# A change to a kernel

A Trainium2 kernel in raw Bass. Each change is traced through the code before it is run; then its result is given, and at the end why.

## The inputs

From the reference program:

~~~python
kernel_name = 'mk_seq_preln_d1_jaxref_r2_fae7c4'
~~~

The reference program's inputs, by name, type and shape:

~~~text
L0_attn_x: float32 [8, 2048, 512]
L0_attn_in_proj_w: float32 [512, 1536]
L0_attn_in_proj_b: float32 [1536]
L0_attn_short_w: float32 [512, 1, 3]
L0_attn_short_b: float32 [512]
L0_attn_fw1: float32 [1, 64]
L0_attn_fb1: float32 [64]
L0_attn_fw2: float32 [64, 128]
L0_attn_fb2: float32 [128]
L0_attn_fw3: float32 [128, 1024]
L0_attn_fb3: float32 [1024]
L0_attn_out_w: float32 [512, 512]
L0_attn_out_b: float32 [512]
L0_ffn_W: float32 [32, 512, 512]
L0_ffn_b: float32 [32, 512]
L0_ffn_ids: int32 [8]
L0_ffn_weights: float32 [8]
~~~

## The kernel

This version passes the check below. Parts that the changes do not touch are left out, as marked.

~~~python
from contextlib import ExitStack
import numpy as np
import concourse.bass as bass
from concourse import mybir
F32 = mybir.dt.float32
F32R = mybir.dt.float32r
I32 = mybir.dt.int32
ALU = mybir.AluOpType
ACT = mybir.ActivationFunctionType
P = 128
B = 8
L = 2048
C = 512
CT = C // P
N1H = P
N2 = L // N1H
N = 2 * L
SLOTS = P
ROWS = 2 * SLOTS
KG = 4
GROUPS = SLOTS // KG
GB = B + 1
# ... lines 23 to 26 left out
def stage_matrices():
    n1 = np.arange(N1H)[:, None, None]
    n2 = np.arange(N2)[None, :, None]
    k1 = np.arange(SLOTS)[None, None, :]
    n = n1 * N2 + n2
    ang = 2 * np.pi * ((n * k1) % N) / N
    sign = np.where(n1[:, :, 0] % 2 == 0, 1.0, -1.0)
    s1 = np.zeros((N1H, N2, SLOTS, 2))
    s1[..., 0] = np.cos(ang)
    s1[..., 1] = -np.sin(ang)
    s1[:, :, 0, 0] = 1.0
    s1[:, :, 0, 1] = sign
    s1x = np.zeros((1, SLOTS, 2))
    ax = 2 * np.pi * (((N - 1) * np.arange(SLOTS)) % N) / N
    s1x[0, :, 0] = np.cos(ax)
    s1x[0, :, 1] = -np.sin(ax)
    s1x[0, 0] = [1.0, -1.0]
    s4 = np.zeros((SLOTS, 2, N2, N1H))
    a4 = ang.transpose(2, 1, 0)
    s4[:, 0] = 2 * np.cos(a4) / N
    s4[:, 1] = -2 * np.sin(a4) / N
    s4[0, 0] = 1.0 / N
    s4[0, 1] = sign.T / N
    m = np.arange(N2)
    a = 2 * np.pi * ((m[:, None] * m[None, :]) % N2) / N2
    c, s = np.cos(a), np.sin(a)
    fwd = np.zeros((2, N2, 2, N2))
    fwd[0, :, 0], fwd[1, :, 0] = c, s
    fwd[0, :, 1], fwd[1, :, 1] = -s, c
    inv = np.zeros((2, N2, 2, N2))
    inv[0, :, 0], inv[1, :, 0] = c, -s
    inv[0, :, 1], inv[1, :, 1] = s, c
    half = N2 // 2
    fsp = np.zeros((2, N2, 2, N2))
    isp = np.zeros((2, N2, 2, N2))
    fsp[0, :, 0, 0] = 1.0
    fsp[0, :, 1, 0] = (-1.0) ** m
    isp[0, 0, 0, :] = 1.0
    isp[1, 0, 0, :] = (-1.0) ** m
    for k in range(1, half):
        fsp[0, :, 0, k], fsp[0, :, 1, k] = c[:, k], -s[:, k]
        isp[0, k, 0, :], isp[1, k, 0, :] = 2 * c[:, k], -2 * s[:, k]
    for k in range(half):
        b = 2 * np.pi * m * (k + 0.5) / N2
        fsp[1, :, 0, half + k], fsp[1, :, 1, half + k] = np.cos(b), -np.sin(b)
        isp[0, half + k, 1, :], isp[1, half + k, 1, :] = 2 * np.cos(b), -2 * np.sin(b)
    def same(f):
        out = np.zeros_like(f)
        out[:, :, 0] = out[:, :, 1] = f[:, :, 0]
# ... lines 76 to 105 stand in the diff
        for stage, lag in stages:
            t = s - lag
            if t >= tiles and not last:
                stage(i + 1, t - tiles)
            elif 0 <= t < tiles:
                stage(i, t)
    for s in range(fill):
        step(0, s, False)
    def one_pass(i, last):
        for s in range(fill, tiles + fill):
            step(i, s, last)
    one_pass(0, False)
    with eng.Fori(1, outer - 1) as i:
        one_pass(i, False)
    one_pass(outer - 1, True)
def old(b, t, n):
    return not (isinstance(b, int) and b * N2 + t < n)
def hyena_adapter_kernel(nc, x, in_w, in_b, short_w, short_b, fw1, fb1, fw2, fb2, fw3, fb3,
                         out_w, out_b, w_ad, b_ad, ids, weights, consts, out):
    ctx = ExitStack()
    spec1 = nc.dram_tensor("spec1", [GB, ROWS * N2, C], F32, kind="Internal").ap()
    spec3 = nc.dram_tensor("spec3", [B, ROWS * N2, C], F32, kind="Internal").ap()
    gate_t = nc.dram_tensor("gate_t", [B, N2, P, C], F32, kind="Internal").ap()
    first_v = nc.dram_tensor("first_v", [B, C], F32, kind="Internal").ap()
    edge_f = nc.dram_tensor("edge_f", [2, P, N2 * C], F32, kind="Internal").ap()
    ad_wt = nc.dram_tensor("ad_wt", [P, CT * C], F32, kind="Internal").ap()
    ad_bias = nc.dram_tensor("ad_bias", [P, C], F32, kind="Internal").ap()
    def sem(name):
        return ctx.enter_context(nc.semaphore(name))
    def mm3(pe, out_ps, w_hi, w_lo, d_hi, d_lo, first, last):
        pe.matmul(out_ps, w_hi, d_hi, start=first, stop=False)
        pe.matmul(out_ps, w_hi, d_lo, start=False, stop=False)
        return pe.matmul(out_ps, w_lo, d_hi, start=False, stop=last)
    def prep():
        with ExitStack() as st:
            def sb(name, shape, dt=F32):
                return st.enter_context(nc.sbuf_tensor(name, shape, dt))
            def ps(name):
                return st.enter_context(nc.psum_tensor(name, [P, C], F32))
# ... lines 145 to 165 left out
            s1 = sb("ps1", [P, N2, ROWS])
            s1x = sb("ps1x", [1, ROWS])
# ... lines 168 to 181 left out
            pA = [ps("pA0"), ps("pA1")]
            pB = [ps("pB0"), ps("pB1")]
# ... lines 184 to 207 left out
            block = st.enter_context(nc.Block())
            LOADS = 15 * 16
            @block.sync
            def _(sp):
# ... lines 212 to 225 left out
                sp.dma_start(s1[:], consts["s1"]).then_inc(loaded, 16)
                sp.dma_start(s1x[:], consts["s1x"]).then_inc(loaded, 16)
# ... lines 228 to 235 left out
                for n2 in range(N2):
                    sp.wait_ge(s1_out, 2 * n2 + 2)
                    for j in range(2):
                        sp.dma_start(spec1[B].rearrange("(j p n) c -> n p j c", j=2, n=N2)[n2][:, j, :],
# ... lines 240 to 246 left out
            @block.gpsimd
            def _(pool):
                pool.memset(ones[:], 1.0).then_inc(zeroed, 1)
                pool.memset(inside[:], 1.0).then_inc(zeroed, 1)
                pool.wait_ge(zeroed, 2)
                pool.memset(inside[:, 0:1], 0.0).then_inc(zeroed, 1)
                pool.memset(inside[:, LP - 1:LP], 0.0).then_inc(zeroed, 1)
                pool.memset(h2[:, 0:1], 0.0).then_inc(zeroed, 1)
                pool.memset(h2[:, LP - 1:LP], 0.0).then_inc(zeroed, 1)
                pool.memset(ht[:, L:L + 1], 0.0).then_inc(zeroed, 1)
                for ct in range(CT):
                    pool.wait_ge(edge_done, 2 * ct + 2)
                    for q, buf in ((0, edge), (1, edge2)):
                        pool.dma_start(edge_f[q].rearrange("p (n c r) -> c p n r", n=N2, c=CT)[ct], buf[:]).then_inc(edge_stored, 16)
                    pool.wait_ge(edge_stored, 32 * (ct + 1))
            @block.scalar
            def _(act):
                act.wait_ge(loaded, LOADS)
                act.activation(h1[:], pos[:], ACT.Gelu, bias=b1c[:], scale=w1c[:]).then_inc(h1_done, 1)
                for q in range(L // C):
                    act.wait_ge(h2_ps, q + 1)
                    act.activation(h2[:, 1 + q * C:1 + (q + 1) * C], pA[q % 2][:], ACT.Gelu, bias=b2c[:]).then_inc(h2_done, 1)
                for e in range(N2 + 2):
                    act.wait_ge(H_ps, e + 1)
                    act.activation(H[:, e, :], pA[e % 2][:], ACT.Copy).then_inc(H_done, 1)
                for ct in range(CT):
                    if ct >= 1:
                        act.wait_ge(edge_done, 2 * ct)
                    for q in range(L // C):
                        act.wait_ge(ht_ps, ct * (L // C) + q + 1)
                        act.activation(ht[:, q * C:(q + 1) * C], pA[q % 2][:], ACT.Identity,
                                       bias=b3c[:, ct:ct + 1]).then_inc(ht_done, 1)
                for n2 in range(N2):
                    for j in range(2):
                        act.wait_ge(s1_ps, 2 * n2 + j + 1)
                        if n2 >= 1:
                            act.wait_ge(s1_stored, 32 * n2)
                        act.activation(s1o[:, j, :], pB[j][:], ACT.Copy).then_inc(s1_out, 1)
            @block.tensor
            def _(pe):
# ... lines 287 to 295 left out
                for e in range(N2 + 2):
                    if e >= 2:
                        pe.wait_ge(H_done, e - 1)
                    cols = slice(e, e + (N1H - 1) * N2 + 1, N2)
# ... lines 300 to 310 left out
                for n2 in range(N2):
                    edge_row = n2 == N2 - 1
                    for j in range(2):
                        if n2 >= 1:
                            pe.wait_ge(s1_out, 2 * n2 + j - 1)
                        mm = pe.matmul(pB[j][:], s1[:, n2, j * P:(j + 1) * P], g[:, n2, :], start=True, stop=not edge_row)
                        if edge_row:
                            mm = pe.matmul(pB[j][:], s1x[:, j * P:(j + 1) * P], g_before[:], start=False, stop=True)
# ... lines 319 to 328 left out
            @block.vector
            def _(dve):
# ... lines 331 to 336 left out
                dve.tensor_tensor(g_before[:], H[0:1, 1, :], tap[0:1, 2, :], ALU.mult).then_inc(g_done, 1)
                for n2 in range(N2):
                    dve.tensor_tensor(g[:, n2, :], H[:, n2, :], tap[:, 0, :], ALU.mult).then_inc(tap_step, 1)
                    for w in (1, 2):
                        dve.tensor_tensor(gx[:, w - 1, :], H[:, n2 + w, :], tap[:, w, :], ALU.mult).then_inc(tap_step, 1)
                    steps += 3
                    for w in (1, 2):
                        dve.wait_ge(tap_step, steps)
                        last = dve.tensor_tensor(g[:, n2, :], g[:, n2, :], gx[:, w - 1, :], ALU.add)
# ... lines 346 to 349 left out
                for ct in range(CT):
# ... lines 351 to 354 left out
                    dve.tensor_tensor_scan(cum[:], ones[:], ht[:, 0:L], 0.0, ALU.mult, ALU.add).then_inc(cum_done, 1)
                    dve.tensor_scalar(edge[:], ht[:, 1:L + 1].rearrange("p (r n) -> p n r", n=N2), tapc[:, ct, 2:3], -1.0,
                                      ALU.mult, ALU.mult).then_inc(edge_done, 1)
                    dve.wait_ge(cum_done, ct + 1)
                    dve.tensor_scalar(edge2[:], cum[:].rearrange("p (r n) -> p n r", n=N2), sbc[:, ct:ct + 1], None,
                                      ALU.mult).then_inc(edge_done, 1)
                for k in range(NIDS):
                    dve.wait_ge(w_in, 32 * (k + 1))
                    if k == 0:
                        dve.tensor_scalar(wsum[:], wload[:], wgt[:, 0:1], None, ALU.mult).then_inc(w_used, 1)
                        dve.tensor_scalar(bsum[:], bload[:], wgt[:, 0:1], None, ALU.mult).then_inc(w_used, 1)
                        continue
                    dve.wait_ge(w_used, 2 * k)
                    dve.scalar_tensor_tensor(wsum[:], wload[:], wgt[:, k:k + 1], wsum[:], ALU.mult, ALU.add).then_inc(w_used, 1)
                    dve.scalar_tensor_tensor(bsum[:], bload[:], wgt[:, k:k + 1], bsum[:], ALU.mult, ALU.add).then_inc(w_used, 1)
# ... lines 370 to 372 left out
    def front():
        with ExitStack() as st:
            def sb(name, shape, dt=F32):
                return st.enter_context(nc.sbuf_tensor(name, shape, dt))
            def ps(name):
                return st.enter_context(nc.psum_tensor(name, [P, C], F32))
            s1h = sb("s1h", [P, N2, ROWS], F32R)
            s1l = sb("s1l", [P, N2, ROWS], F32R)
# ... lines 381 to 405 left out
            psT = [ps("psT0"), ps("psT1")]
            psV = [ps("psV0"), ps("psV1")]
            psS = [ps("psS0"), ps("psS1")]
            psX = [ps("psX0"), ps("psX1")]
# ... lines 410 to 416 left out
            x_in = [sem(f"f_x_in{i}") for i in range(2)]
# ... lines 418 to 438 left out
            block = st.enter_context(nc.Block())
# ... lines 440 to 444 left out
            @block.sync
            def _(sp):
# ... lines 447 to 454 left out
                sp.dma_start(raw[:, 0:N2 * ROWS], consts["s1"].rearrange("p n r -> p (n r)")).then_inc(w_in, 16)
                def load_x(b, t):
# ... lines 457 to 460 left out
                    sp.dma_start(xg[:, slot], x[b].rearrange("(p n) c -> p n c", n=N2)[:, t:t + SUB, :]).then_inc(x_in[slot], 16)
                def store(b, t):
# ... lines 463 to 472 left out
                                     s1o[:, slot, j]).then_inc(s_stored[slot], 16)
                def store_x2(b, t):
                    if t % SUB != SUB - 1:
                        return
                    slot = (t // SUB) % 2
                    sp.wait_ge(x2_out, tile_no(b, t) + 1)
# ... lines 479 to 485 stand in the diff
                sp.wait_ge(v0_out, 16 * B)
            @block.scalar
            def _(act):
                wraw = raw[:, 0:CT * 3 * C].rearrange("p (k c w) -> p k c w", k=CT, w=3)
                act.wait_ge(w_in, 16 * CT)
                act.activation(wvh[:], wraw[:, :, :, 0], ACT.Copy).then_inc(hi_split, 1)
                act.activation(wgh[:], wraw[:, :, :, 2], ACT.Copy).then_inc(hi_split, 1)
                act.wait_ge(w_in, 16 * (CT + 1))
                act.activation(s1h[:].rearrange("p n r -> p (n r)"), raw[:, 0:N2 * ROWS], ACT.Copy).then_inc(hi_split, 1)
                act.wait_ge(small_in, 48)
                def norm(b, t):
# ... lines 497 to 504 left out
                def nt_high(b, t):
# ... lines 506 to 509 left out
                    act.activation(nth[:, g, :, (t % SUB) * P:(t % SUB + 1) * P],
                                   psT[t % 2][:].rearrange("p (k r) -> p k r", k=CT), ACT.Copy).then_inc(nt_hi, 1)
                def v_high(b, t):
# ... lines 513 to 515 left out
                    act.activation(vh[:, t % 2], v[:, t % 2], ACT.Copy).then_inc(v_hi, 1)
                def s_copy(b, t):
                    slot = (t // SUB) % 2
                    act.wait_ge(s_ps, 2 * tile_no(b, t) + 1)
                    if t % SUB == 0 and old(b, t, 2 * SUB):
                        act.wait_ge(s_stored[slot], 32 * (b * (Q // 2) + t // (2 * SUB)))
                    act.activation(s1o[:, slot, 0, t % SUB], psS[0][:], ACT.Copy).then_inc(s_out0, 1)
                def x2_copy(b, t):
                    slot, ct = (t // SUB) % 2, t % SUB
                    act.wait_ge(x2_ps, tile_no(b, t) + 1)
                    if ct == 0 and old(b, t, 2 * SUB):
# ... lines 527 to 533 stand in the diff
                pool.memset(eps[:], EPS).then_inc(power_set, 1)
                pool.memset(minus[:], -1.0).then_inc(power_set, 1)
                pool.wait_ge(w_split, 3)
                pool.wait_ge(power_set, 3)
                def scalars(b, t):
                    if t % SUB:
                        return
                    slot = (t // SUB) % 2
                    n = group_no(b, t)
                    pool.wait_ge(mv_done, (n + 1) * SUB)
                    if old(b, t, 2 * SUB):
                        pool.wait_ge(xn_done, (n - 1) * SUB)
                    pool.tensor_tensor(rstd[:, slot], mv[:, slot, :, 1], eps[:], ALU.add).then_inc(pow_step, 1)
                    pool.tensor_tensor(shift[:, slot], mv[:, slot, :, 0], minus[:], ALU.mult).then_inc(pow_step, 1)
                    pool.wait_ge(pow_step, 3 * n + 2)
                    pool.tensor_tensor(rstd[:, slot], rstd[:, slot], power[:], ALU.pow).then_inc(pow_step, 1)
                    pool.wait_ge(pow_step, 3 * n + 3)
                    pool.tensor_tensor(shift[:, slot], shift[:, slot], rstd[:, slot], ALU.mult).then_inc(norm_ready, 1)
# ... lines 552 to 558 stand in the diff
                pe.wait_ge(small_in, 48)
                def turn(b, t):
                    pe.wait_ge(xn_done, tile_no(b, t) + 1)
                    if old(b, t, 2):
                        pe.wait_ge(nt_lo, tile_no(b, t) - 1)
                    for kt in range(CT):
                        mm = pe.transpose(psT[t % 2][:, kt * P:(kt + 1) * P], xn[:, t % 2, kt * P:(kt + 1) * P], ident[:])
                    mm.then_inc(t_ps, 1)
                def project_v(b, t):
# ... lines 568 to 576 left out
                def project_x2(b, t):
# ... lines 578 to 583 left out
                    mm.then_inc(x2_ps, 1)
                def stage1(b, t):
                    pe.wait_ge(v_lo, tile_no(b, t) + 1)
                    for j in range(2):
                        if old(b, t, 1):
                            pe.wait_ge((s_out0, s_out1)[j], tile_no(b, t))
# ... lines 590 to 596 stand in the diff
                dve.wait_ge(hi_split, 2)
                dve.tensor_tensor(wvl[:], wraw[:, :, :, 0], wvh[:].bitcast(F32), ALU.subtract).then_inc(w_split, 1)
                dve.tensor_tensor(wgl[:], wraw[:, :, :, 2], wgh[:].bitcast(F32), ALU.subtract).then_inc(w_split, 1)
                dve.wait_ge(hi_split, 3)
                dve.tensor_tensor(s1l[:].rearrange("p n r -> p (n r)"), raw[:, 0:N2 * ROWS],
                                  s1h[:].rearrange("p n r -> p (n r)").bitcast(F32), ALU.subtract).then_inc(w_split, 1)
# ... lines 603 to 605 left out
                def moments(b, t):
# ... lines 607 to 610 left out
                    dve.wait_ge(x_in[slot], 16 * (b * (Q // 2) + t // (2 * SUB) + 1))
# ... lines 612 to 619 left out
                def nt_low(b, t):
# ... lines 621 to 627 left out
                def v_bias(b, t):
# ... lines 629 to 631 left out
                    if t == 2:
                        dve.wait_ge(v0_out, 16 * (b + 1))
                    dve.tensor_tensor(v[:, t % 2], psV[t % 2][:], bvr, ALU.add).then_inc(v_done, 1)
                def s_copy(b, t):
                    slot = (t // SUB) % 2
                    dve.wait_ge(s_ps, 2 * tile_no(b, t) + 2)
# ... lines 638 to 654 stand in the diff
            psW = [ps("m_psW0"), ps("m_psW1")]
            small_in = sem("m_small_in")
            x_in = [sem(f"m_x_in{i}") for i in range(2)]
# ... lines 658 to 663 stand in the diff
            stored = [sem(f"m_stored{i}") for i in range(2)]
            block = st.enter_context(nc.Block())
            T = 2 * GB
            def group(i, t):
                return i * 2 + t // GB
            def data_no(i, t):
# ... lines 670 to 676 stand in the diff
            def _(sp):
                sp.dma_start(mats[:], consts["mid"]).then_inc(small_in, 16)
                def load(i, t):
                    if t % GB:
                        return
                    par = t // GB
                    if not early(i, t):
                        sp.wait_ge(z_ps, (group(i, t) - 1) * B)
                    sp.dma_start(xin[:, par], spec1.rearrange("b (g p) c -> g p b c", p=P)[group(i, t)]
                                 if isinstance(i, int) else
                                 spec1.rearrange("b (g p) c -> g p b c", p=P)[bass.ds(group(i, t), 1)].rearrange(
                                     "g p b c -> (g p) b c")).then_inc(x_in[par], 16)
                def store(i, t):
                    if t % GB != GB - 1:
                        return
                    par = t // GB
                    sp.wait_ge(w_out, data_no(i, t) + 1)
                    sp.dma_start(spec3.rearrange("b (g p) c -> g p b c", p=P)[group(i, t)]
                                 if isinstance(i, int) else
                                 spec3.rearrange("b (g p) c -> g p b c", p=P)[bass.ds(group(i, t), 1)].rearrange(
                                     "g p b c -> (g p) b c"), wo[:, par]).then_inc(stored[par], 16)
                pipelined(sp, GROUPS // 2, T, [(load, 0), (store, 2)])
                for par in range(2):
                    sp.wait_ge(stored[par], 16 * GROUPS // 2)
            @block.tensor
            def _(pe):
                pe.wait_ge(small_in, 16)
                def stage2(i, t):
                    par = t // GB
                    if t % GB == 0:
                        pe.wait_ge(x_in[par], 16 * (i + 1))
                        if not early(i, t, 1):
                            pe.wait_ge(f_done, 2 * group(i, t))
                        for m in (1, 2):
                            pe.matmul(psF[m - 1][:], kind(m, i, t), xin[:, par, B, :], start=True, stop=True).then_inc(f_ps, 1)
# ... lines 712 to 718 stand in the diff
                    if t % GB == 0:
# ... lines 720 to 731 stand in the diff
                    if t % GB:
                        return
                    par = t // GB
# ... lines 735 to 742 stand in the diff
                    par, b = t // GB, t % GB - 1
                    act.wait_ge(w_ps, data_no(i, t) + 1)
# ... lines 745 to 754 stand in the diff
                    n = data_no(i, t)
                    dve.wait_ge(z_ps, n + 1)
# ... lines 757 to 766 stand in the diff
                return st.enter_context(nc.sbuf_tensor(name, shape, dt))
            def ps(name):
                return st.enter_context(nc.psum_tensor(name, [P, C], F32))
            s4 = sb("b_s4", [P, 2, N2, P])
            woh = sb("woh", [P, CT, C], F32R)
            wol = sb("wol", [P, CT, C], F32R)
# ... lines 773 to 776 left out
            v0 = sb("b_v0", [P, CT, B])
            bor = sb("bor", [P, C])
            bfr = sb("bfr", [P, C])
            ident = sb("b_ident", [P, P])
            D = 4
            fin = sb("b_fin", [P, 2, 2, C])
            gin = sb("b_gin", [P, 2, CT, P])
            xin = sb("b_xin", [P, D, C])
# ... lines 785 to 801 left out
            psC = [ps("b_psC0"), ps("b_psC1")]
            psO = [ps("b_psO0"), ps("b_psO1")]
            psT = [ps("b_psT0"), ps("b_psT1")]
            psF = [ps("b_psF0"), ps("b_psF1")]
# ... lines 806 to 814 left out
            x_in = [sem(f"b_x_in{i}") for i in range(D)]
            corr_step = sem("b_corr_step")
            corr_done = sem("b_corr_done")
            xb_done = sem("b_xb_done")
# ... lines 819 to 837 left out
            block = st.enter_context(nc.Block())
            def no(b, t):
                return b * N2 + t
            @block.sync
            def _(sp):
                sp.dma_start(s4[:], consts["s4"].rearrange("(j p) n r -> p j n r", p=P)).then_inc(small_in, 16)
                for q in range(2):
                    sp.dma_start(edge[:, q], edge_f[q].rearrange("p (n c) -> p n c", n=N2)).then_inc(small_in, 16)
                with nc.allow_non_contiguous_dma(reason="4096 words, once"):
                    for ct in range(CT):
                        sp.dma_start(v0[:, ct], first_v.rearrange("b (c p) -> c p b", p=P)[ct]).then_inc(small_in, 16)
                sp.dma_start(bor[:], out_b.rearrange("(a c) -> a c", a=1).partition_broadcast(P)).then_inc(small_in, 16)
                sp.dma_start(bfr[:], ad_bias).then_inc(small_in, 16)
                sp.dma_start(ident[:], consts["ident"]).then_inc(small_in, 16)
                sp.dma_start(raw[:], out_w.rearrange("(k p) c -> p k c", p=P)).then_inc(raw_in, 16)
                sp.wait_ge(lo_split, 1)
                sp.dma_start(raw[:], ad_wt.rearrange("p (k c) -> p k c", k=CT)).then_inc(raw_in, 16)
                def load_conv(b, t):
                    if old(b, t, 2):
                        sp.wait_ge(c_ps, no(b, t) - 1)
                    sp.dma_start(fin[:, t % 2], spec3[b].rearrange("(j p n) c -> n p j c", j=2, n=N2)[t]).then_inc(f_in[t % 2], 16)
                def load_gate(b, t):
                    if old(b, t, 2):
                        sp.wait_ge(o_done, no(b, t) - 1)
                    sp.dma_start(gin[:, t % 2], gate_t[b, t].rearrange("p (c r) -> p c r", c=CT)).then_inc(g_in[t % 2], 16)
                def load_x(b, t):
                    if old(b, t, D):
                        sp.wait_ge(y_done, no(b, t) - D + 1)
                    sp.dma_start(xin[:, t % D], x[b].rearrange("(p n) c -> n p c", n=N2)[t]).then_inc(x_in[t % D], 16)
                pipelined(sp, B, N2, [(load_conv, 0), (load_gate, 0), (load_x, 0)])
            @block.gpsimd
            def _(pool):
# ... lines 870 to 874 left out
                def scalars(b, t):
# ... lines 876 to 879 left out
                    pool.tensor_tensor(r, mv[:, 1:2], eps[:], ALU.add).then_inc(pow_step, 1)
                    pool.tensor_tensor(m, mv[:, 0:1], minus[:], ALU.mult).then_inc(pow_step, 1)
# ... lines 882 to 884 left out
                    pool.tensor_tensor(m, m, r, ALU.mult).then_inc(norm_ready, 1)
                def correct(b, t):
                    if old(b, t, 2):
                        pool.wait_ge(o_done, no(b, t) - 1)
                    pool.sem_inc(passed_pool, 1)
                    v0b = v0[:, :, b:b + 1] if isinstance(b, int) else v0[:, :, bass.ds(b, 1)]
                    pool.tensor_tensor(corr[:, t % 2].rearrange("p (c r) -> p c r", c=CT),
                                       edge[:, 0, t].rearrange("p (c r) -> p c r", c=CT),
# ... lines 893 to 907 stand in the diff
                act.activation(woh[:], raw[:], ACT.Copy).then_inc(hi_split, 1)
                act.wait_ge(raw_in, 32)
                act.activation(wfh[:], raw[:], ACT.Copy).then_inc(hi_split, 1)
                def o_high(b, t):
                    act.wait_ge(o_done, no(b, t) + 1)
                    if old(b, t, 2):
                        act.wait_ge(o_ps, no(b, t) - 1)
                    act.activation(oh[:, t % 2], o[:], ACT.Copy).then_inc(o_hi, 1)
                def norm(b, t):
                    act.wait_ge(norm_ready, no(b, t) + 1)
                    if old(b, t, 2):
                        act.wait_ge(t_ps, no(b, t) - 1)
                    act.activation(z[:, t % 2], y[:, t % 2], ACT.Identity, bias=shift[:, t % 2:t % 2 + 1],
                                   scale=rstd[:, t % 2:t % 2 + 1]).then_inc(z_done, 1)
                def z_high(b, t):
                    act.wait_ge(t_ps, no(b, t) + 1)
                    if old(b, t, 2):
                        act.wait_ge(ff_ps, no(b, t) - 1)
                    act.activation(zh[:, t % 2], psT[t % 2][:], ACT.Copy).then_inc(z_hi, 1)
# ... lines 927 to 933 stand in the diff
            def _(pe):
                pe.wait_ge(small_in, 16 * 10)
                pe.wait_ge(lo_split, 2)
                def conv(b, t):
                    pe.wait_ge(f_in[t % 2], 16 * (b * (N2 // 2) + t // 2 + 1))
                    if old(b, t, 2):
                        pe.wait_ge(a_done, no(b, t) - 1)
                    for ct in range(CT):
                        for j in range(2):
                            mm = pe.matmul(psC[t % 2][:, ct * P:(ct + 1) * P], fin[:, t % 2, j, ct * P:(ct + 1) * P],
                                           s4[:, j, t, :], start=(j == 0), stop=(j == 1))
                    mm.then_inc(c_ps, 1)
                def project(b, t):
# ... lines 947 to 953 left out
                def turn(b, t):
# ... lines 955 to 959 left out
                    mm.then_inc(t_ps, 1)
                def adapt(b, t):
                    pe.wait_ge(z_lo, no(b, t) + 1)
                    if old(b, t, 2):
                        pe.wait_ge(res_done, no(b, t) - 1)
                    for ct in range(CT):
# ... lines 966 to 977 stand in the diff
                    dve.tensor_tensor(corr[:, t % 2], psC[t % 2][:], corr[:, t % 2], ALU.add).then_inc(a_done, 1)
                    dve.wait_ge(a_done, no(b, t) + 1)
                    dve.wait_ge(g_in[t % 2], 16 * (b * (N2 // 2) + t // 2 + 1))
                    if old(b, t, 1):
                        dve.wait_ge(o_lo, no(b, t))
                    dve.tensor_tensor(o[:], corr[:, t % 2], gin[:, t % 2].rearrange("p c r -> p (c r)"),
                                      ALU.mult).then_inc(o_done, 1)
                def o_low(b, t):
                    dve.wait_ge(o_hi, no(b, t) + 1)
                    dve.tensor_tensor(ol[:, t % 2], o[:], oh[:, t % 2].bitcast(F32), ALU.subtract).then_inc(o_lo, 1)
                def residual(b, t):
                    dve.wait_ge(o_ps, no(b, t) + 1)
                    dve.wait_ge(xb_done, no(b, t) + 1)
# ... lines 991 to 993 left out
                    dve.tensor_tensor(y[:, t % 2], psO[t % 2][:], xin[:, t % D], ALU.add).then_inc(y_done, 1)
# ... lines 995 to 1001 left out
                def z_low(b, t):
                    dve.wait_ge(z_hi, no(b, t) + 1)
                    dve.tensor_tensor(zl[:, t % 2], psT[t % 2][:], zh[:, t % 2].bitcast(F32), ALU.subtract).then_inc(z_lo, 1)
                def finish(b, t):
                    dve.wait_ge(ff_ps, no(b, t) + 1)
                    dve.wait_ge(yb_done, no(b, t) + 1)
# ... lines 1008 to 1014 stand in the diff
    back()
_INS = ['L0_attn_x', 'L0_attn_in_proj_w', 'L0_attn_in_proj_b', 'L0_attn_short_w', 'L0_attn_short_b', 'L0_attn_fw1',
        'L0_attn_fb1', 'L0_attn_fw2', 'L0_attn_fb2', 'L0_attn_fw3', 'L0_attn_fb3', 'L0_attn_out_w', 'L0_attn_out_b',
        'L0_ffn_W', 'L0_ffn_b', 'L0_ffn_ids', 'L0_ffn_weights']
def kernel(**inputs):
    import concourse.bacc as _bacc
# ... lines 1021 to 1023 left out
    for name in _INS:
        a = np.ascontiguousarray(inputs[name])
        arrays[f"in_{name}_dram"] = a
        args.append(nc.dram_tensor(f"in_{name}_dram", a.shape, mybir.dt.from_np(a.dtype), kind="ExternalInput").ap())
    for name, a in stage_matrices().items():
        a = np.ascontiguousarray(a)
        arrays[f"const_{name}_dram"] = a
        consts[name] = nc.dram_tensor(f"const_{name}_dram", a.shape, mybir.dt.from_np(a.dtype), kind="ExternalInput").ap()
    out = nc.dram_tensor("out_0_dram", (B, L, C), F32, kind="ExternalOutput").ap()
# ... lines 1033 to 1035 left out
~~~

## The check

Each version is built for the chip and then run in the instruction-level simulator with its race detector on. The run must end, and the outputs must be finite and agree with the reference within bounds. A version can fail by a data race, a semaphore race, a deadlock, NaN or inf, wrong values, a read of memory that it has not written, or a refusal by the build. The simulator fills memory that was never written with NaN and refuses most reads of bytes that still belong to an earlier tile.

## Change 1, to the kernel above

~~~diff
--- before.py
+++ after.py
@@ -76,30 +76,30 @@
         return out
     def cross(f):
         out = np.zeros_like(f)
-        out[:, :, 0] = out[:, :, 1] = f[:, :, 1]
-        return out
-    def turned(f):
-        out = np.zeros_like(f)
-        out[0], out[1] = f[1], -f[0]
+        out[:, :, 0], out[:, :, 1] = -f[:, :, 1], f[:, :, 1]
         return out
     same_sp, cross_sp = same(fsp), cross(fsp)
     same_sp[:, :, 1, 0] = fsp[:, :, 1, 0]
     cross_sp[:, :, :, 0] = 0.0
     def tile(first, rest):
-        out = np.zeros((KG, 2 * N2, KG, 2 * N2))
+        out = np.zeros((2, KG, N2, 2, KG, N2))
         for g in range(KG):
-            out[g, :, g, :] = (first if g == 0 else rest).reshape(2 * N2, 2 * N2)
+            out[:, g, :, :, g, :] = first if g == 0 else rest
         return out.reshape(P, P)
-    kinds = [(fwd, fsp), (same(fwd), same_sp), (cross(fwd), cross_sp), (inv, isp), (turned(inv), turned(isp))]
+    kinds = [(fwd, fsp), (same(fwd), same_sp), (cross(fwd), cross_sp), (inv, isp)]
     mid = np.stack([tile(sp, g) for g, sp in kinds] + [tile(g, g) for g, sp in kinds], axis=1)
     return {
         "pos": np.linspace(0.0, 1.0, L).astype(np.float32).reshape(1, L),
-        "s1": s1.reshape(N1H, N2, ROWS).astype(np.float32),
-        "s1x": s1x.reshape(1, ROWS).astype(np.float32),
-        "s4": s4.reshape(ROWS, N2, N1H).astype(np.float32),
+        "s1": in_groups(s1.reshape(N1H, N2, ROWS), 2).astype(np.float32),
+        "s1x": in_groups(s1x.reshape(1, ROWS), 1).astype(np.float32),
+        "s4": in_groups(s4.reshape(ROWS, N2, N1H), 0).astype(np.float32),
         "mid": mid.astype(np.float32),
         "ident": np.eye(P, dtype=np.float32),
     }
+def in_groups(a, axis):
+    shape = a.shape
+    a = a.reshape(shape[:axis] + (GROUPS, KG, 2) + shape[axis + 1:])
+    return np.ascontiguousarray(a.swapaxes(axis + 1, axis + 2)).reshape(shape)
 def pipelined(eng, outer, tiles, stages):
     fill = max(lag for _, lag in stages)
     def step(i, s, last):
@@ -479,7 +479,7 @@
                     sp.sem_inc(passed_sp, 1)
                     sp.dma_start(gate_t[b].rearrange("n p c -> p n c")[:, t - SUB + 1:t + 1, :],
                                  gto[:, slot].rearrange("p n c r -> p n (c r)")).then_inc(x2_stored[slot], 16)
-                pipelined(sp, B, N2, [(load_x, 0), (store, 6), (store_x2, 8)])
+                pipelined(sp, B, N2, [(load_x, 0), (store, 8), (store_x2, 10)])
                 for slot in range(2):
                     sp.wait_ge(s_stored[slot], 16 * 2 * B * Q // 2)
                     sp.wait_ge(x2_stored[slot], 16 * B * Q // 2)
@@ -527,7 +527,7 @@
                         act.wait_ge(x2_stored[slot], 16 * (b * (Q // 2) + t // (2 * SUB)))
                     act.activation(gto[:, slot, :, ct, :], psX[ct % 2][:].rearrange("p (n r) -> p n r", n=SUB),
                                    ACT.Identity, bias=bgc[:, ct:ct + 1]).then_inc(x2_out, 1)
-                pipelined(act, B, N2, [(norm, 0), (nt_high, 0), (v_high, 1), (x2_copy, 4), (s_copy, 2)])
+                pipelined(act, B, N2, [(nt_high, 2), (v_high, 3), (norm, 1), (x2_copy, 6), (s_copy, 4)])
             @block.gpsimd
             def _(pool):
                 pool.memset(power[:], -0.5).then_inc(power_set, 1)
@@ -552,7 +552,7 @@
                 def v_low(b, t):
                     pool.wait_ge(v_hi, tile_no(b, t) + 1)
                     pool.tensor_tensor(vl[:, t % 2], v[:, t % 2], vh[:, t % 2].bitcast(F32), ALU.subtract).then_inc(v_lo, 1)
-                pipelined(pool, B, N2, [(scalars, 0), (v_low, 1)])
+                pipelined(pool, B, N2, [(scalars, 0), (v_low, 3)])
             @block.tensor
             def _(pe):
                 pe.wait_ge(w_split, 3)
@@ -590,7 +590,7 @@
                         mm = mm3(pe, psS[j][:], s1h[:, t, j * P:(j + 1) * P], s1l[:, t, j * P:(j + 1) * P],
                                  vh[:, t % 2], vl[:, t % 2], True, True)
                         mm.then_inc(s_ps, 1)
-                pipelined(pe, B, N2, [(turn, 0), (project_v, 1), (project_x2, 4), (stage1, 2)])
+                pipelined(pe, B, N2, [(turn, 2), (project_v, 3), (project_x2, 6), (stage1, 4)])
             @block.vector
             def _(dve):
                 wraw = raw[:, 0:CT * 3 * C].rearrange("p (k c w) -> p k c w", k=CT, w=3)
@@ -638,17 +638,20 @@
                     if t % SUB == 0 and old(b, t, 2 * SUB):
                         dve.wait_ge(s_stored[slot], 32 * (b * (Q // 2) + t // (2 * SUB)))
                     dve.tensor_copy(s1o[:, slot, 1, t % SUB], psS[1][:]).then_inc(s_out1, 1)
-                pipelined(dve, B, N2, [(moments, 0), (nt_low, 0), (v_bias, 1), (s_copy, 2)])
+                pipelined(dve, B, N2, [(nt_low, 2), (v_bias, 3), (moments, 0), (s_copy, 4)])
     def middle():
         with ExitStack() as st:
             def sb(name, shape, dt=F32):
                 return st.enter_context(nc.sbuf_tensor(name, shape, dt))
             def ps(name):
                 return st.enter_context(nc.psum_tensor(name, [P, C], F32))
-            mats = sb("mats", [P, 10, P])
+            mats = sb("mats", [P, 8, P])
             xin = sb("m_xin", [P, 2, GB, C])
             spec = sb("m_spec", [P, 2, 2, C])
-            u = sb("m_u", [P, 2, 2, C])
+            zs = sb("m_zs", [P, 2, C])
+            m1 = sb("m_m1", [P, 2, C])
+            m2 = sb("m_m2", [P, 2, C])
+            u = sb("m_u", [P, 2, C])
             wo = sb("m_wo", [P, 2, B, C])
             psZ = [ps("m_psZ0"), ps("m_psZ1")]
             psF = [ps("m_psF0"), ps("m_psF1")]
@@ -658,6 +661,9 @@
             f_ps = sem("m_f_ps")
             f_done = sem("m_f_done")
             z_ps = sem("m_z_ps")
+            zs_done = sem("m_zs_done")
+            m1_done = sem("m_m1_done")
+            m2_done = sem("m_m2_done")
             u_done = sem("m_u_done")
             w_ps = sem("m_w_ps")
             w_out = sem("m_w_out")
@@ -670,7 +676,7 @@
                 return group(i, t) * B + t % GB - 1
             def kind(m, i, t):
                 first = isinstance(i, int) and i == 0 and t < GB
-                return mats[:, m if first else m + 5, :]
+                return mats[:, m if first else m + 4, :]
             def early(i, t, first_groups=2):
                 return isinstance(i, int) and i == 0 and t // GB < first_groups
             @block.sync
@@ -712,7 +718,8 @@
                         return
                     n = data_no(i, t)
                     if not (early(i, t, 1) and t < 3):
-                        pe.wait_ge(u_done, 2 * (n - 1))
+                        pe.wait_ge(m1_done, n - 1)
+                        pe.wait_ge(zs_done, 2 * (n - 1))
                     pe.matmul(psZ[(t % GB - 1) % 2][:], kind(0, i, t), xin[:, par, t % GB - 1, :],
                               start=True, stop=True).then_inc(z_ps, 1)
                 def stage3(i, t):
@@ -720,12 +727,11 @@
                         return
                     n = data_no(i, t)
                     k = (t % GB - 1) % 2
-                    pe.wait_ge(u_done, 2 * n + 2)
+                    pe.wait_ge(u_done, n + 1)
                     if not (early(i, t, 1) and t < 3):
                         pe.wait_ge(w_out, n - 1)
-                    pe.matmul(psW[k][:], kind(3, i, t), u[:, k, 0, :], start=True, stop=False)
-                    pe.matmul(psW[k][:], kind(4, i, t), u[:, k, 1, :], start=False, stop=True).then_inc(w_ps, 1)
-                pipelined(pe, GROUPS // 2, T, [(stage2, 0), (stage3, 1)])
+                    pe.matmul(psW[k][:], kind(3, i, t), u[:, k, :], start=True, stop=True).then_inc(w_ps, 1)
+                pipelined(pe, GROUPS // 2, T, [(stage2, 0), (stage3, 3)])
             @block.scalar
             def _(act):
                 def spectrum(i, t):
@@ -735,8 +741,18 @@
                     for m in range(2):
                         act.wait_ge(f_ps, 2 * group(i, t) + m + 1)
                         if m == 0 and not early(i, t):
-                            act.wait_ge(u_done, 2 * (group(i, t) - 1) * B)
+                            act.wait_ge(u_done, (group(i, t) - 1) * B)
                         act.activation(spec[:, par, m, :], psF[m][:], ACT.Copy).then_inc(f_done, 1)
+                def swap(i, t):
+                    if t % GB == 0:
+                        return
+                    k = (t % GB - 1) % 2
+                    act.wait_ge(z_ps, data_no(i, t) + 1)
+                    if not (early(i, t, 1) and t < 3):
+                        act.wait_ge(m2_done, data_no(i, t) - 1)
+                    for half in range(2):
+                        act.activation(zs[(1 - half) * 64:(2 - half) * 64, k, :], psZ[k][half * 64:(half + 1) * 64, :],
+                                       ACT.Copy).then_inc(zs_done, 1)
                 def out_copy(i, t):
                     if t % GB == 0:
                         return
@@ -745,10 +761,24 @@
                     if b == 0 and not early(i, t):
                         act.wait_ge(stored[par], 16 * i)
                     act.activation(wo[:, par, b, :], psW[b % 2][:], ACT.Copy).then_inc(w_out, 1)
-                pipelined(act, GROUPS // 2, T, [(spectrum, 0), (out_copy, 1)])
+                pipelined(act, GROUPS // 2, T, [(spectrum, 0), (swap, 0), (out_copy, 3)])
+            @block.gpsimd
+            def _(pool):
+                def cross_part(i, t):
+                    if t % GB == 0:
+                        return
+                    par, b = t // GB, t % GB - 1
+                    n = data_no(i, t)
+                    if b == 0:
+                        pool.wait_ge(f_done, 2 * group(i, t) + 2)
+                    if not (early(i, t, 1) and b < 2):
+                        pool.wait_ge(u_done, n - 1)
+                    pool.wait_ge(zs_done, 2 * n + 2)
+                    pool.tensor_tensor(m2[:, b % 2, :], zs[:, b % 2, :], spec[:, par, 1, :], ALU.mult).then_inc(m2_done, 1)
+                pipelined(pool, GROUPS // 2, T, [(cross_part, 0)])
             @block.vector
             def _(dve):
-                def product(i, t):
+                def same_part(i, t):
                     if t % GB == 0:
                         return
                     par, b = t // GB, t % GB - 1
@@ -757,10 +787,19 @@
                     if b == 0:
                         dve.wait_ge(f_done, 2 * group(i, t) + 2)
                     if not (early(i, t, 1) and b < 2):
+                        dve.wait_ge(u_done, n - 1)
+                    dve.tensor_tensor(m1[:, b % 2, :], psZ[b % 2][:], spec[:, par, 0, :], ALU.mult).then_inc(m1_done, 1)
+                def product(i, t):
+                    if t % GB == 0:
+                        return
+                    b = t % GB - 1
+                    n = data_no(i, t)
+                    dve.wait_ge(m1_done, n + 1)
+                    dve.wait_ge(m2_done, n + 1)
+                    if not (early(i, t, 1) and b < 2):
                         dve.wait_ge(w_ps, n - 1)
-                    for m in range(2):
-                        dve.tensor_tensor(u[:, b % 2, m, :], psZ[b % 2][:], spec[:, par, m, :], ALU.mult).then_inc(u_done, 1)
-                pipelined(dve, GROUPS // 2, T, [(product, 0)])
+                    dve.tensor_tensor(u[:, b % 2, :], m1[:, b % 2, :], m2[:, b % 2, :], ALU.add).then_inc(u_done, 1)
+                pipelined(dve, GROUPS // 2, T, [(same_part, 0), (product, 1)])
     def back():
         with ExitStack() as st:
             def sb(name, shape, dt=F32):
@@ -893,15 +932,12 @@
                                        v0b.to_broadcast([P, CT, P]), ALU.mult).then_inc(corr_step, 1)
                     pool.wait_ge(corr_step, no(b, t) + 1)
                     pool.tensor_tensor(corr[:, t % 2], corr[:, t % 2], edge[:, 1, t], ALU.add).then_inc(corr_done, 1)
-                def bias_x(b, t):
-                    pool.wait_ge(x_in[t % D], 16 * (b * (N2 // D) + t // D + 1))
-                    pool.tensor_tensor(xin[:, t % D], xin[:, t % D], bor[:], ALU.add).then_inc(xb_done, 1)
                 def bias_y(b, t):
                     pool.wait_ge(y_done, no(b, t) + 1)
                     if old(b, t, 2):
                         pool.wait_ge(res_done, no(b, t) - 1)
                     pool.tensor_tensor(yb[:, t % 2], y[:, t % 2], bfr[:], ALU.add).then_inc(yb_done, 1)
-                pipelined(pool, B, N2, [(scalars, 1), (correct, 0), (bias_x, 0), (bias_y, 1)])
+                pipelined(pool, B, N2, [(scalars, 2), (bias_y, 2), (correct, 0)])
             @block.scalar
             def _(act):
                 act.wait_ge(raw_in, 16)
@@ -927,7 +963,7 @@
                 def store(b, t):
                     act.wait_ge(res_done, no(b, t) + 1)
                     act.dma_start(out[b].rearrange("(p n) c -> n p c", n=N2)[t], res[:, t % 2]).then_inc(out_stored[t % 2], 16)
-                pipelined(act, B, N2, [(norm, 1), (o_high, 0), (z_high, 1), (store, 3)])
+                pipelined(act, B, N2, [(o_high, 1), (norm, 2), (z_high, 3), (store, 5)])
                 for i in range(2):
                     act.wait_ge(out_stored[i], 16 * B * N2 // 2)
             @block.tensor
@@ -966,12 +1002,15 @@
                         mm = mm3(pe, psF[t % 2][:], zh[:, t % 2, ct * P:(ct + 1) * P], zl[:, t % 2, ct * P:(ct + 1) * P],
                                  wfh[:, ct], wfl[:, ct], ct == 0, ct == CT - 1)
                     mm.then_inc(ff_ps, 1)
-                pipelined(pe, B, N2, [(project, 1), (conv, 0), (adapt, 2), (turn, 1)])
+                pipelined(pe, B, N2, [(conv, 1), (project, 2), (turn, 3), (adapt, 4)])
             @block.vector
             def _(dve):
                 for k, (hi, lo) in enumerate(((woh, wol), (wfh, wfl))):
                     dve.wait_ge(hi_split, k + 1)
                     dve.tensor_tensor(lo[:], raw[:], hi[:].bitcast(F32), ALU.subtract).then_inc(lo_split, 1)
+                def bias_x(b, t):
+                    dve.wait_ge(x_in[t % D], 16 * (b * (N2 // D) + t // D + 1))
+                    dve.tensor_tensor(xin[:, t % D], xin[:, t % D], bor[:], ALU.add).then_inc(xb_done, 1)
                 def gate(b, t):
                     dve.wait_ge(corr_done, no(b, t) + 1)
                     dve.wait_ge(c_ps, no(b, t) + 1)
@@ -1008,7 +1047,7 @@
                     if old(b, t, 2):
                         dve.wait_ge(out_stored[t % 2], 16 * (b * (N2 // 2) + t // 2))
                     dve.tensor_tensor(res[:, t % 2], psF[t % 2][:], yb[:, t % 2], ALU.add).then_inc(res_done, 1)
-                pipelined(dve, B, N2, [(residual, 1), (gate, 0), (o_low, 0), (finish, 2), (z_low, 1)])
+                pipelined(dve, B, N2, [(bias_x, 0), (gate, 1), (o_low, 1), (residual, 2), (z_low, 3), (finish, 4)])
     prep()
     front()
     middle()
~~~

### Trace

**Step 1. Hunks in order.**
- Constants: `cross` now gives (-Im, Im), `turned` is gone, `tile` goes part-major, `mid` shrinks to 8 matrices, and `in_groups` reorders rows of `s1`, `s1x`, `s4`.
- Front: SP, ACT, pool, PE and DVE get new lags and list orders; no buffer changes.
- Middle: `mats` has 8 entries; `zs`, `m1`, `m2` are new and `u` loses an axis. New semaphores are `zs_done`, `m1_done`, `m2_done`. ACT gains `swap` (reads `psZ`), pool gains `cross_part`, DVE is split into `same_part` and `product`, and stage3 is one matmul at lag 3.
- Back: `bias_x` moves from pool to DVE (touches `xin`, `bor`, `x_in`, `xb_done`); all lags change except those of SP.

**Step 2. Do the row order and the matrices still agree?** The old row was slot*2+part. `in_groups` splits 256 into (32, 4, 2) and swaps the last two, so row = group*8 + part*4 + kg. With N2 = 16 inside, a group's partition is part*64 + kg*16 + n2. `out[:, g, :, :, g, :]` of shape (2,16,2,16) in (2,4,16,2,4,16) matches. `s4` is reordered on axis 0 in the same way, and spec3 keeps the row order. Closed.

**Step 3. Is the product right?** m1 = (zr·fr, zi·fr). `zs` holds (zi, zr), because half 0 goes to 64..127 and half 1 to 0..63. m2 = (-zi·fi, zr·fi). The sum is the complex product, so `inv` alone suffices. For slot 0 of group 0, `cross_sp[:, :, :, 0] = 0.0` and `same_sp[:, :, 1, 0]` keep two real products. `kind` uses m and m+4 with m in 0..3, which fits 8. The arithmetic holds.

**Step 4. Does the front deadlock?** `scalars(0)` waits `mv_done` >= 4. In the old order `nt_low(0)` followed `moments(0)` in step 0 and depended on that count through `norm`, so `moments(0)` must supply the whole group. New: at DVE step 2, `nt_low(0)` needs ACT `nt_high(0)` (step 2), PE `turn(0)` (step 2), ACT `norm(0)` (step 1) and pool `scalars(0)` (step 0). At step 8 `moments(8)` follows `nt_low(6)`, which needs `norm(6)` of group 1, ready since DVE step 4. Pool `v_low(s-3)` needs `v_high` at ACT step s and `v_bias` at DVE step s, while `scalars(s)` before it needs DVE `moments(s)`; `v_bias(s-3)` does not need that `scalars`. Stores kept a distance of 4 from their copies: 8 against 4, 10 against 6. No cycle appears. The waits in the hidden part of `moments` and `load_x` cannot be checked.

**Step 5. Middle counts.** n = 0: z_ps 1, zs_done 2, m1_done 1, m2_done 1, u_done 1, w_ps 1. For n = 2, stage2 waits `m1_done` 1 and `zs_done` 2, so both readers of `psZ[0]` are finished. `cross_part` n = 2 waits `u_done` 1, so m2[0] has been consumed; `same_part` does likewise. `swap` n = 2 waits `m2_done` 1. `product` waits `w_ps` n-1. `spectrum` for group 2 waits `u_done` 8, which covers group 0's reads of spec on both engines. Last n = 255: stage3 waits 256, and 256 products are made. PE step t+3 needs u(t) from DVE step t+1; no cycle. Pool's operands `zs`, `spec`, `m2` are all SBUF, hence legal there.

**Step 6. Can ACT and DVE meet on `psZ`?** `swap` waits `z_ps` n+1 and reads `psZ[k]`. `same_part` waits `dve.wait_ge(z_ps, n + 1)` and reads all of `psZ[b % 2]`, the same bank. No semaphore orders one against the other; `zs_done` and `m1_done` go to PE and pool only. The Trainium skill's PSUM page states that a ScalarE read against a VectorE read in one bank and quadrant raises PSUM_COLLISION. Both start on the same increment, so overlap is likely. Whether the detector counts read against read is not shown. This is a real fault on the chip.

**Step 7. Back schedule: is there a cycle?** Pool step t runs `scalars(t-2)`, `bias_y(t-2)`, `correct(t)`. `bias_y(t-2)` waits for `finish(t-4)` at DVE step t. DVE step t needs only `correct(t-1)` for `gate(t-1)`, and `finish(t-4)` needs `bias_y(t-4)` from pool step t-2 and PE `adapt(t-4)` at step t. `z_low(t-3)` needs ACT `z_high(t-3)` after `norm(t-2)`, which needs `scalars(t-2)`, issued before `bias_y`. It advances.

**Step 8. Who orders `bor` before `bias_x` on DVE?** SP loads it with `sp.dma_start(bor[:], out_b...).then_inc(small_in, 16)`. The read is `dve.tensor_tensor(xin[:, t % D], xin[:, t % D], bor[:], ALU.add)`. The DVE stream is printed from its start: for k = 0, 1 it waits `hi_split` and subtracts, then runs the pipeline. Step 0 is `bias_x(0)`, whose only wait is `x_in[0]` >= 16. Nothing there waits `small_in`.

Is it indirect? `hi_split` comes from ACT, which starts with `act.wait_ge(raw_in, 16)` and then `act.wait_ge(raw_in, 32)`; neither is `small_in`. `corr_done` from pool would come with `gate(0)`, but that is step 1, after `bias_x(0)`. PE's `pe.wait_ge(small_in, 16 * 10)` reaches DVE first through `c_ps`, also in `gate`. So the first read has no completion wait for `bor`.

**Step 9. Does the shared SP queue save it?** The DMA page says that completion is not FIFO per issuing engine and that the order an author has is the completion semaphore. A k = 16 successor's strongly ordered increments may in fact trail the earlier writes, so the bytes may well be right. As synchronization, though, `x_in[0]` speaks for the xin load, not for `bor`. The access stays unordered by any semaphore.

**Step 10. Remaining places.** `xin` itself is safe: `load_x(t)` waits `y_done` for t-4, `residual` waits `xb_done`, and `bias_x` waits `x_in`. `res` and `yb` slots keep their waits. The SBUF change in the middle is a few KiB.

**Step 11. Weighing.** No deadlock, shape or arithmetic fault emerged. Two unordered pairs did: the `bor` DMA write against DVE `bias_x(0)`, present in every build, and the ACT and DVE reads of one `psZ` bank. In program order the `psZ` pair comes first, but the `bor` write-read pair is the surer one for a race detector. Both are the same class, so a data race is forecast; a pass remains possible if same-queue DMAs count as ordered and concurrent reads are tolerated.

Verdict before the run: it fails with a data race (chance of passing: 17 in 100).

### Result

The version failed with a data race.

~~~text
PsumBankConflict: PSUM bank conflict (core 0): DVE READ(m_psZ0) and the earlier Activation READ(m_psZ0) both use PSUM bank 0, partitions 0-31, and nothing orders them: the earlier instruction is Activation instruction #717 and engine DVE is only synchronized with Activation instructions through #716.
Prior Instruction I-5458 : ACT Activation wait:S[m_z_ps]>=1 out=[dt.float32@m_zs_set+65536:[[1024, 64], [1, 512]]] in=[dt.float32@m_psZ0_set:[[512, 64], [1, 512]], 0, 1, 0] func=ActivationFunctionType.Copy  update:S[m_zs_done]++1
Current Instruction I-6123 : DVE TensorTensor wait:S[m_f_done]>=2 out=[dt.float32@m_m1_set:[[1024, 128], [1, 512]]] in=[dt.float32@m_psZ0_set:[[512, 128], [1, 512]], dt.float32@m_spec_set:[[2048, 128], [1, 512]]] op=AluOpType.mult  update:S[m_m1_done]++1
~~~

## Trying a fix

Step 6 found this: `swap` (Activation, waiting `m_z_ps` >= 1) and `same_part` (DVE) both read `m_psZ0`, bank 0, and DVE knows Activation only through #716, not #717. DVE must wait for both `zs_done` increments. Step 8's missing `small_in` wait before `bias_x` is mended too.

~~~diff
--- before.py
+++ after.py
@@ -785,4 +785,5 @@
                     n = data_no(i, t)
                     dve.wait_ge(z_ps, n + 1)
+                    dve.wait_ge(zs_done, 2 * n + 2)
                     if b == 0:
                         dve.wait_ge(f_done, 2 * group(i, t) + 2)
@@ -1009,4 +1010,5 @@
                     dve.wait_ge(hi_split, k + 1)
                     dve.tensor_tensor(lo[:], raw[:], hi[:].bitcast(F32), ALU.subtract).then_inc(lo_split, 1)
+                dve.wait_ge(small_in, 16 * 10)
                 def bias_x(b, t):
                     dve.wait_ge(x_in[t % D], 16 * (b * (N2 // D) + t // D + 1))
~~~

`zs_done` >= 2n + 2 puts both halves of `swap` before the DVE read, and `stage2` still waits for both readers before it overwrites the bank. `swap(n)` needs `m2_done` only from tile n - 2, so no cycle forms. All ten `small_in` loads are issued before SP first waits, so 160 is reachable. The remaining risk is a later fault in left-out lines, since the run stopped in the middle phase and the reordered back phase was not reached. Chance of passing: 80 in 100.

The patched version passed the check.

The run confirms the `psZ` order; the patched version was not run on a chip. The `zs_done` wait cures the fault and gives up overlap of the two reads of a bank. "DVE must wait" is too strong: ACT could wait on `m1_done` instead. The `small_in` wait, tested only together with it, is not a proven cure. "Missing" is false: `x_in[0]` >= 16 already covers `bor`, so that wait adds more order than needed.

## Why change 1 failed

The PSUM page gives the rule: two engines may not access one bank and quadrant at once, reads against reads included. Before the change only DVE's `product` read `psZ`, so no second reader existed. A chip would be harmed too where the reads overlap: that page measured ScalarE-read with VectorE-read raising PSUM_COLLISION and mostly returning wrong data.

The trace in hindsight. Step 6 decided it and names the reported pair. It errs in "`zs_done` and `m1_done` go to PE and pool only": `product` runs `dve.wait_ge(m1_done, n + 1)`, and pool never waits on `m1_done`; the finding stands.

Step 1's "all lags change except those of SP" is false: `correct` stays at 0, and so does `bias_x`. Its "new lags and list orders" for the front is false of SP, pool and PE, whose lists keep their order; only ACT and DVE are reordered.

Step 11 calls the `bor` pair "the surer one"; the message names `psZ`. By the DMA page, k is 16 for both 128-partition loads and each increment lands after that engine's earlier writes, so `x_in[0]` >= 16 covers `bor`. Step 8's "no completion wait for `bor`" and step 9's "stays unordered by any semaphore" are therefore false, and step 11's "Two unordered pairs" falls with them. The patched version waits on `small_in` there, so its pass neither supports nor refutes those claims.

Step 4 left hidden waits open; the patched version ran to its end without a deadlock.

To carry over. When a change gives a PSUM bank a second engine that accesses the same 32-partition quadrant, reading or writing, check that the waits order one access after the other's completion, directly or through another engine; two waits on the producer's semaphore alone release both readers onto the same bank.
